# A change to a kernel

A Trainium2 kernel in raw Bass. Each change is traced through the code before it is run; then its result is given, and at the end why.

## The inputs

From the reference program:

~~~python
kernel_name = 'mk_recurrent_d1_jaxref_r4_062429'
_drawn_inputs = setup_inputs
def setup_inputs(seed: int=0):
    np.random.seed(seed)
    _w = jnp.asarray
    def _L0_attn_setup():
        import jax, jax.numpy as jnp
        import numpy as np
        DIM = 256
        NUM_HEADS = 16
        DIM_HEAD = DIM // NUM_HEADS
        NORM = DIM_HEAD ** (-0.5)
        key = jax.random.key(seed)
        k0, k1, k2, k3 = jax.random.split(key, 4)
        B, N = (2, 512)
        x = jax.random.normal(k0, (B, N, DIM), dtype=jnp.float32)
        Wq = jax.random.normal(k1, (NUM_HEADS, DIM_HEAD, DIM_HEAD), dtype=jnp.float32) * DIM_HEAD ** (-0.5)
        Wp = jax.random.normal(k2, (DIM, DIM), dtype=jnp.float32) * DIM ** (-0.5)
        bp = jax.random.normal(k3, (DIM,), dtype=jnp.float32) * 0.01
        return {'x': x, 'Wq': Wq, 'Wp': Wp, 'bp': bp}
    _L0_attn_in = _L0_attn_setup()
    def _L0_ffn_setup():
        import jax, jax.numpy as jnp
        import numpy as np
        import math
        BETA = 0.9
        THRESHOLD = 1.0
        NUM_STEPS = 5
        ALPHA = 2.0
        @jax.custom_vjp
        def spike_fn(u):
            return (u > 0).astype(u.dtype)
        def _spike_fwd(u):
            return (spike_fn(u), u)
        def _spike_bwd(u, g):
            s = jnp.pi / 2.0 * ALPHA * u
            return (g * (ALPHA / 2.0) / (1.0 + s * s),)
        spike_fn.defvjp(_spike_fwd, _spike_bwd)
        key = jax.random.key(seed)
        k1, k2, k3 = jax.random.split(key, 3)
        n_embd = 256
        x = jax.random.normal(k1, (4, 512, n_embd), dtype=jnp.float32)
        W_fc = jax.random.normal(k2, (4 * n_embd, n_embd), dtype=jnp.float32) / math.sqrt(n_embd)
        W_proj = jax.random.normal(k3, (n_embd, 4 * n_embd), dtype=jnp.float32) / math.sqrt(4 * n_embd)
        return {'x': x, 'W_fc': W_fc, 'W_proj': W_proj}
    _L0_ffn_in = _L0_ffn_setup()
    _d = {'L0_attn_x': _L0_attn_in['x'], 'L0_attn_Wq': _L0_attn_in['Wq'], 'L0_attn_Wp': _L0_attn_in['Wp'], 'L0_attn_bp': _L0_attn_in['bp'], 'L0_ffn_W_fc': _L0_ffn_in['W_fc'], 'L0_ffn_W_proj': _L0_ffn_in['W_proj']}
    _x0 = _d['L0_attn_x']
    _d['L0_attn_x'] = jax.random.normal(jax.random.fold_in(jax.random.key(seed), 1), (16, 1024, 256), dtype=_x0.dtype)
    del _x0
    return _d
def setup_inputs(seed=0):
    import zlib
    import numpy as np
    out = dict(_drawn_inputs(seed))
    spreads = {}
    factors = {'L0_attn_bp': 8.0}
    for name, (base, spread) in spreads.items():
        noise = np.random.default_rng([zlib.crc32(name.encode()), seed]).standard_normal(out[name].shape)
        drawn = base * np.exp(spread * noise) if base else spread * noise
        out[name] = jnp.asarray(drawn.astype(out[name].dtype))
    for name, factor in factors.items():
        out[name] = (out[name] * factor).astype(out[name].dtype)
    return out
~~~

## The kernel

This version passes the check below. Parts that the changes do not touch are left out, as marked.

~~~python
from contextlib import ExitStack
from concourse import mybir
FP32 = mybir.dt.float32
FP16 = mybir.dt.float16
BF16 = mybir.dt.bfloat16
INT32 = mybir.dt.int32
ALU = mybir.AluOpType
ACT = mybir.ActivationFunctionType
AX = mybir.AxisListType
B, N, D = 16, 1024, 256
H, DH = 16, 16
F = 4 * D
P = 128
TT = N // P
KD = D // P
KF = F // P
HALF = 512
NH = N // HALF
G = 4
NG = H // G
UNITS = NH * NG
STEPS = UNITS * TT
STRIP = P // G
ROUND = 2
LAG = 7
BLOCKS = {0: 3, 3: 4, 7: 3, 10: 3, 13: 3}
SHARE = [3, 4, 3, 3, 3]
TURNS = [(2 * TT * unit + at, length) for unit in range(UNITS) for at, length in BLOCKS.items()]
LAP = 2
BASES = (0, 64)
ROWS = 64 + 49
LN_EPS = 1e-5
BETA, THRESHOLD, SPIKE_STEPS = 0.9, 1.0, 5
QS = 1024.0
SCORE_SCALE = 4.0 / (QS * QS)
TWO_CROW = 0x6C006C00
CROW = 4096.0
SHIFT = 15.5
R2MAX = 130.0
XS = 1024.0
WS = 4096.0
HS = 64.0
RS = 1024.0
WMAX = 15.0
# ... lines 45 to 47 left out
    def count(y):
        mem, spikes = np.float32(0), 0
        for _ in range(SPIKE_STEPS):
            reset = np.float32(mem - np.float32(THRESHOLD) > 0)
            mem = np.float32(np.float32(np.float32(BETA) * mem) + y) - reset * np.float32(THRESHOLD)
            spikes += int(mem - np.float32(THRESHOLD) > 0)
        return spikes
# ... lines 55 to 62 left out
FC, Y, PROJ, XT, Q, C = "fc", "y", "proj", "xt", "q", "c"
COUNT = {FC: KF * NH, Y: TT // 2, PROJ: TT // 2, XT: KD * NH, Q: KD * NH, C: NH}
PREP = [(XT, k) for k in range(4)] + [(Q, k) for k in range(4)] + [(C, k) for k in range(2)]
TAIL = [(PROJ, k) for k in range(2, 4)]
BANK = {FC: [k % KF % 3 for k in range(16)], Y: [1, 2, 1, 2], PROJ: [2, 0, 2, 0], XT: [0, 0, 2, 0], Q: [1, 2, 0, 0], C: [1, 2]}
TERMS = ((0, 0), (0, 1), (1, 0))
PIECES = {FC: 6, Y: 48, PROJ: 12}
COLUMNS = {FC: 2, Y: 1, PROJ: 1}
PLAIN = [(XT, 2, 0, 0), (XT, 3, 1, 0), (Q, 0, 2, 0), (Q, 1, 3, 0), (Q, 2, 4, 0), (Q, 3, 4, -1), (C, 0, 5, 0), (C, 1, 6, 0)]
def prep_groups(exact):
    return [group for group in PREP if not (exact and group[0] == C)]
def prep_bank(n):
    return n % 3
def stretches(first, last):
    return (0, 0, 12, 29, 40) if first else (0, 9, 18, 27, 36) if last else (0, 9, 20, 30, 40)
def streams(first, last):
    early = [[(0, FC, k) for k in range(1, 8)] + [(-1, PROJ, 2), (-1, PROJ, 3)],
             [(0, FC, k) for k in range(8)] + [(-1, PROJ, 2)]]
    second = [[(0, Y, 0), (0, FC, 8), (0, Y, 1)], [(-1, PROJ, 3), (0, Y, 1), (0, Y, 0)]]
    if first:
        early = [[], []]
        second = [[(0, Y, 0), (0, Y, 1), (0, FC, 8)], [(0, Y, 1), (0, Y, 0), None]]
    return [(early, [12] * 9), (second, [48, 48, 12] if first else [60, 48]),
            ([[(0, FC, k) for k in range(9, 16)] + [(0, PROJ, 0), (0, PROJ, 1)], [(0, FC, k) for k in range(8, 16)] + [(0, PROJ, 0)]], [12] * 9),
            ([[(0, Y, 2), None if last else (1, FC, 0), (0, Y, 3)], [(0, PROJ, 1), (0, Y, 3), (0, Y, 2)]], [60, 48])]
def slot_starts(begin, end, lengths):
    share = [SHARE[i % len(BLOCKS)] for i in range(begin, end)]
    at, slot, starts = 0, begin, []
    for n, length in enumerate(lengths):
        upto = max(slot + 1, begin + round((at + length) / sum(lengths) * (end - begin)))
        own = share[slot - begin:upto - begin]
        starts += [(at + length * sum(own[:i]) / sum(own), slot + i) for i in range(upto - slot)]
        at, slot = at + length, upto
    return starts
def plan(first, last, exact):
    slots, ends = [[] for _ in TURNS], {}
    begins = stretches(first, last)
    for n, (pair, lengths) in enumerate(streams(first, last)):
        if not pair[0]:
            continue
        starts = slot_starts(begins[n], begins[n + 1], lengths)
        pieces = []
        for rows, groups in enumerate(pair):
            at = 0
            for group in groups:
                if group is None:
                    at += 12
                    continue
                kind = group[1]
                for i in range(PIECES[kind]):
                    pieces.append((at, rows, group, i))
                    at += COLUMNS[kind]
        opened = {pair[1][0]} if n != 1 or not first else set()
        for at, rows, group, i in sorted(pieces):
            kind = group[1]
            slot = [index for start, index in starts if start <= at + 1e-6][-1]
            own = [other for other in pieces if other[2] == group]
            later = group in opened or any(other[0] < at - COLUMNS[kind] * i for other in own if other[1] != rows)
            if exact:
                if i == PIECES[kind] - 1 and later:
                    slots[slot].append(group + (None, 0, True, True))
            else:
                slots[slot].append(group + (rows, i, not later, later))
            if i == PIECES[kind] - 1 and later:
                ends[group] = slot + 0.99
        if last:
            continue
        whole = []
        if n == 1:
            whole = [(XT, k, (8 if first else 11) + k) for k in range(2)]
        if n == 2:
            at = [[index for start, index in starts if 12 * half - 1e-6 <= start < 12 * half + 12 - 1e-6] for half in range(9)]
            whole = [(kind, k, at[half][which]) for kind, k, half, which in PLAIN]
        for kind, k, slot in whole:
            if not (exact and kind == C):
                slots[slot].append((1, kind, k, None, 0, True, True))
                ends[(1, kind, k)] = slot + 0.98
    if exact:
        for pieces in slots:
            pieces.sort(key=lambda piece: piece[2] if piece[1] == Y else 0)
    ahead = [(0, FC, k) for k in range(KF)] if first else []
    for group in ahead:
        ends[group] = -1.0 + 0.1 * group[2]
    return ahead, slots, ends
def placed(first, last, at):
    usual, own = stretches(False, False), stretches(first, last)
    n = max(n for n in range(4) if usual[n] <= at)
    return own[n] + (at - usual[n]) * (own[n + 1] - own[n]) / (usual[n + 1] - usual[n])
# ... lines 151 to 155 left out
        self.q_out = sem(f"{way}_q_out")
# ... lines 157 to 160 left out
        self.xhi_set = sem(f"{way}_xhi_set")
# ... lines 162 to 170 left out
        self.qhi_set = sem(f"{way}_qhi_set")
# ... lines 172 to 188 left out
        self.sq_set = sem(f"{way}_sq_set")
# ... lines 190 to 197 left out
        self.pe_done = {kind: sem(f"{way}_pe_{kind}") for kind in COUNT}
def build(nc, x, wq_t, wq_e, wp_s, bp, wfc_t, wfc_rows, wproj_t, consts, q_scratch, c_scratch, q_own_scratch,
# ... lines 200 to 204 left out
    with ctx:
        def sb(name, shape, dtype):
            return ctx.enter_context(nc.sbuf_tensor(name, shape, dtype))
        def sem(name):
            return ctx.enter_context(nc.semaphore(name))
# ... lines 210 to 226 left out
        q_hi = sb("q_hi", [P, KD, N], FP16)
# ... lines 228 to 235 left out
        NE = 4 * ROUND
# ... lines 237 to 245 left out
        def halves(tensor):
            flat = tensor[:, :, :].rearrange("p a b -> p (a b)").bitcast(FP16)
            return flat.rearrange("p (s a b) -> p s a b", s=2, a=tensor.shape[1])
        w_fc16, w_proj16, w_p16, h_t16, scaled_t16 = (halves(t) for t in (w_fc, w_proj, w_p, h_t, acc_t))
        xn_t16 = [halves(t) for t in xn_t]
# ... lines 251 to 264 left out
        scores = [ctx.enter_context(nc.psum_tensor(f"scores{i}", [P, 2, HALF], FP32)) for i in range(2)]
        acc = ctx.enter_context(nc.psum_tensor("acc", [P, HALF], FP32))
        aux = [ctx.enter_context(nc.psum_tensor(f"aux{i}", [P, HALF], FP32)) for i in range(3)]
# ... lines 268 to 283 left out
        bounded, general = Signals(sem, "bounded"), Signals(sem, "general")
        def wait(eng, semaphore, value):
            if not (isinstance(value, int) and value <= 0):
                eng.wait_ge(semaphore, value)
        def wait_apart(eng, semaphore, value):
            wait(eng, semaphore, value)
            eng.nop(nofuse=True)
        def emptied(s, kind, b, k):
            return {FC: (s.fc_taken, b * 16 + (k + 1)), Y: (s.y_set, b * 4 + (k + 1)), PROJ: (s.s_set, b * 4 + (k + 1)),
                    XT: (s.xnt_set, b * 4 + (k + 1)), Q: (s.qlo_set, b * 4 + (k + 1)), C: (s.c_set, b * 2 + (k + 1))}[kind]
        block = ctx.enter_context(nc.Block())
        def batches(eng, body):
            body(0, 0, True, False)
            with nc.Fori(1, B - LAP, LAP, engines=(eng.engine,), hint_back_edge=True) as b:
                for n in range(LAP):
                    body(b + n, (1 + n) % 2, False, False)
            body(B - 1, (B - 1) % 2, False, True)
        def in_general(eng, run):
            eng.wait_ge(bounded.out_done, B * 32)
            eng.wait_ge(flag_set, 1)
            beyond = eng.value_load(flag[0:1, 0:1], min_val=0, max_val=1)
            with eng.If(beyond > 0):
                run(general, True)
        @block.sync
        def _(sp):
# ... lines 309 to 321 left out
            def run(s, exact):
                stack_loads = 16 * (4 if exact else 14)
                def load_x(b):
                    wait_apart(sp, s.pe_done[XT], b * 4)
                    wait_apart(sp, s.vones_set, b * 4)
                    sp.dma_start(x_tok[:, :, :], x_v[b, :, :, :]).then_inc(s.x_in, 16)
                def store_q(b):
# ... lines 329 to 331 left out
                    if exact:
                        for k in range(KD):
                            sp.dma_start(q_own_scratch[8 * k:8 * k + 8, :, :], q_own[:, k, :]).then_inc(s.q_out, 16)
                        wait_apart(sp, s.q_out, b * 32 + 32)
                        return
                    for part, q in enumerate((q_hi, q_lo)):
                        for k in range(KD):
                            sp.dma_start(q_scratch[8 * k:8 * k + 8, part, :, :], q[:, k, :]).then_inc(s.q_out, 16)
                    sp.wait_ge(s.c_set, b * 2 + 2)
                    sp.dma_start(c_scratch, c_row[:, :]).then_inc(s.c_out, 16)
                    wait_apart(sp, s.q_out, b * 64 + 64)
                    wait_apart(sp, s.c_out, b * 16 + 16)
                def load_stack(b, g):
# ... lines 345 to 360 left out
                def store_out(b, half):
                    sp.wait_ge(s.comb_set, b * 4 + (2 * half + 2))
                    sp.dma_start(out_v[b, :, 4 * half:4 * half + 4, :], x_out[:, :, :]).then_inc(s.out_done, 16)
                def load_again(b, half):
                    wait(sp, s.out_done, b * 32 + 16 * half)
                    sp.dma_start(x_out[:, :, :], x_v[b, :, 4 * half:4 * half + 4, :]).then_inc(s.x_again, 16)
                def place_max(b):
                    sp.wait_ge(s.max_set, b * 129 + 129)
                    sp.dma_start(max_scratch, row_max_t).then_inc(s.max_out, 16)
                    wait_apart(sp, s.max_out, b * 16 + 16)
                    wait(sp, s.scored, b * 128)
                    for half in range(NH):
                        for odd, base in enumerate(BASES):
                            sp.dma_start(q_rows[half][base + 32:base + 33, :, :],
                                         max_scratch.rearrange("(a i w s t) n -> w s a i (t n)", a=1, w=2, i=H // 2, s=NH)[odd, half]) \
                                .then_inc(s.max_in, 16)
                def load_checks():
                    sp.wait_ge(s.pe_done[XT], B * 4)
                    sp.wait_ge(s.vones_set, B * 4)
                    sp.dma_start(fc_rows[:, :, :], wfc_rows.rearrange("(k p) d -> p k d", p=P)).then_inc(checks_in, 16)
                    sp.dma_start(proj_again[:, :, :], wproj_t).then_inc(checks_in, 16)
                def collect_bound():
                    sp.wait_ge(used_set, 12)
                    sp.dma_start(bound_scratch, used_most[:, :]).then_inc(flag_out, 16)
                    sp.wait_ge(flag_out, 16)
                    sp.dma_start(used_all, bound_scratch.rearrange("p a -> a p")).then_inc(flag_in, 16)
# ... lines 387 to 393 left out
                for g in range(NG):
                    load_stack(0, g)
                def body(b, parity, first, last):
                    if exact:
                        place_max(b)
# ... lines 399 to 423 left out
        def _(pe):
            def run(s, exact):
                def product(out, a, b, first=True, last=True):
                    for n, (x, y) in enumerate(TERMS):
                        ins = nc.tensor.matmul(out, a(x), b(y), start=first and n == 0, stop=last and n == 2)
                    return ins
                def half_piece(b, parity, kind, k, rows, i, begins, ends, bank):
                    here = slice(64 * rows, 64 * rows + 64)
                    x, y = TERMS[i % 3]
# ... lines 433 to 451 left out
                def half_ready(b, kind, k):
                    return s.half_done[kind], b * COUNT[kind] + (k + 1 - (KF if kind == FC else 0))
                def whole_group(b, parity, kind, k, bank):
                    half = k // KF if kind == FC else k // 2
                    cols = slice(half * HALF, (half + 1) * HALF)
# ... lines 457 to 497 left out
                    else:
                        pe.wait_ge(s.sq_set, b * 4 + (2 * k + 2))
                        for chunk in range(KD):
                            ins = nc.tensor.matmul(bank[0:H, :], head_sum[:, chunk, :], q_sq[:, chunk, k * HALF:(k + 1) * HALF],
                                                   start=chunk == 0, stop=chunk == KD - 1)
                    ins.then_inc(s.pe_done[kind], 1)
                def sums(b, at, upto):
                    while at < upto:
# ... lines 506 to 509 left out
                        if j == 0 and low == 0:
                            wait(pe, s.acct_set, b * 8 + unit)
                            if half == 0:
                                pe.wait_ge(s.vones_set, b * 4 + (g + 1))
# ... lines 514 to 538 left out
                def score(bank, head, half, j):
                    base, at = BASES[head % 2], head // 2
                    if not exact:
                        return nc.tensor.matmul(bank, key_stack[base:base + 49, at, j * P:(j + 1) * P],
                                                query_stack[base:base + 49, at, half * HALF:(half + 1) * HALF], start=True, stop=True)
                    nc.tensor.matmul(bank, q_rows[j // 4][base:base + DH, at, j % 4 * P:(j % 4 + 1) * P],
                                     q_rows[half][base:base + DH, at, :], start=True, stop=False)
                    return nc.tensor.matmul(bank, pick_max[base:base + 33, :], q_rows[half][base:base + 33, at, :], start=False, stop=True)
                def score_tile(b, tile):
                    unit, j = tile // (2 * TT), tile // 2 % TT
                    half, g = unit // NG, unit % NG
                    if tile % (2 * TT) == 0 and half == 0 and not exact:
                        pe.wait_ge(s.stack_in[g], b * 224 + 224)
                    wait(pe, s.exp_done, b * 128 + (tile - 1))
                    for n in range(2):
                        ins = score(scores[tile % 2][:, n, :], G * g + 2 * (tile % 2) + n, half, j)
                    ins.then_inc(s.scored, 1)
# ... lines 556 to 575 left out
                if exact:
                    pe.wait_ge(fold_again, 1)
                def body(b, parity, first, last):
                    ahead, slots, _ = plan(first, last, exact)
                    if exact:
                        wait(pe, s.exp_done, b * 128)
                        row_maxima(b)
                    if first:
# ... lines 584 to 588 left out
                    def bank_free(group):
                        offset, kind, k = group
                        bank = BANK[kind][k]
                        before, of, which = holder[bank]
                        pe.wait_ge(*emptied(s, of, b + before, which))
                        holder[bank] = group
                        return aux[bank]
                    def side(piece):
# ... lines 597 to 607 left out
                        if ends and i == 0:
                            pe.wait_ge(*half_ready(b + offset, kind, k))
                        ins = half_piece(b + offset, (parity + offset) % 2, kind, k, rows, i, begins, ends, bank)
                        if ends and i == PIECES[kind] - 1:
                            ins.then_inc(s.pe_done[kind], 1)
                        if begins and i == PIECES[kind] - 1:
                            ins.then_inc(s.half_done[kind], 1)
# ... lines 615 to 627 left out
                        score_tile(b, at + 1)
                        early = len(pieces) if length == 3 else len(pieces) * 3 // 5
                        for piece in pieces[:early]:
                            side(piece)
                        score_tile(b, at + 2)
                        for piece in pieces[early:]:
                            side(piece)
                        if length == 4:
                            score_tile(b, at + 3)
                batches(pe, body)
                sums(B - 1, 2 * STEPS - LAG, 2 * STEPS)
                for (kind, k), free in zip(TAIL, ((s.y_set, B * 4), (s.s_set, (B - 1) * 4 + 2))):
                    pe.wait_ge(*free)
                    whole_group(B - 1, (B - 1) % 2, kind, k, aux[BANK[kind][k]])
            run(bounded, False)
            in_general(pe, run)
        @block.scalar
        def _(act):
            def run(s, exact):
                def x_hi(k, bank):
                    chunk, half = k % 2, k // 2
                    act.wait_ge(s.pe_done[XT], k + 1)
                    nc.scalar.activation(xn_t16[0][:, 0, chunk, half * HALF:(half + 1) * HALF], bank[:, :], ACT.Copy,
                                         scale=XS).then_inc(s.xhi_set, 1)
                def tanh(b, k):
                    act.wait_ge(s.cnt_link, b * 20 + (k + 1) * 5)
                    nc.scalar.activation(y_sb[:, k % 2, :], cnt[:, k, :], ACT.Tanh, scale=0.5 / SPIKE_STEPS).then_inc(s.th_set, 1)
                if not exact:
                    act.wait_ge(wq_in, H * 16)
                    nc.scalar.activation(w_q16[:, 0, :, :], w_q[:, :, :], ACT.Copy, scale=WS).then_inc(wq_split, 1)
                if not exact:
                    for k in range(4):
                        x_hi(k, aux[prep_bank(k)])
                if not exact:
                    act.wait_ge(fc_staged, 16)
                    nc.scalar.activation(w_fc16[:, 0, :, :], fc_stage, ACT.Copy, scale=WS).then_inc(fc_split, 1)
                else:
                    act.wait_ge(folded, 2)
                    nc.scalar.activation(w_p[:, :, :], fold_bank, ACT.Copy).then_inc(fold_again, 1)
                def relu_ahead(k):
                    act.wait_ge(s.pe_done[FC], k + 1)
                    wait(act, s.h_set, k - 1)
                    nc.scalar.activation(r[:, k % 2, :], aux[BANK[FC][k]][:, :], ACT.Relu, scale=HS ** 0.5 / (XS * WS)).then_inc(s.relu_set, 1)
                if not exact:
                    act.wait_ge(folded, 1)
                    nc.scalar.activation(w_p16[:, 0, :, :], fold_bank, ACT.Copy, scale=WS).then_inc(wp_split, 1)
                    for k in range(KF):
                        relu_ahead(k)
                        if k == 1:
                            act.wait_ge(proj_staged, 16)
                            nc.scalar.activation(w_proj16[:, 0, :, :], proj_stage, ACT.Copy, scale=WS).then_inc(proj_split, 1)
                def body(b, parity, first, last):
                    tasks = [(0, 30), (1, 35)]
                    if not first:
                        tasks = [(-2, 4), (-1, 17)] + tasks
                    after = [(k, int(placed(first, last, turn))) for k, turn in tasks]
                    for turn, (at, length) in enumerate(TURNS):
                        for tile in range(at, at + length):
                            act.wait_ge(s.scored, b * 128 + (tile + 1))
                            wait(act, s.pv_done, b * 128 + (2 * ((tile - NE) // 2) + 2))
                            nc.scalar.activation(e[:, tile % NE, :, :], scores[tile % 2][:, :, :], ACT.Exp,
                                                 scale=4.0 if exact else SCORE_SCALE).then_inc(s.exp_done, 1)
                        for k, when in after:
                            if when == turn:
                                tanh(b - (k < 0), k % 4)
                batches(act, body)
                for k in range(2, 4):
                    tanh(B - 1, k)
            run(bounded, False)
            in_general(act, run)
        @block.vector
        def _(dve):
            nc.vector.memset(w_q[:, :, :], 0.0).then_inc(w_set, 1)
            nc.vector.memset(w_fold[:, :, :], 0.0).then_inc(w_set, 1)
            nc.vector.memset(minus_half[:, :], -0.5).then_inc(w_set, 1)
            nc.vector.memset(key_row[0], TWO_CROW).then_inc(key_row_set, 1)
            dve.wait_ge(const_in, 16)
            nc.vector.tensor_copy(head_sum[:, :, :], const[:, P:P + KD * H].rearrange("p (k h) -> p k h", k=KD)).then_inc(w_set, 1)
            nc.vector.memset(c_min[:, :], 0.0).then_inc(c_init, 1)
            nc.vector.memset(used[:, :], 0.0).then_inc(used_set, 1)
            def run(s, exact):
                def ln_stats(b, t):
                    if t == 0:
                        dve.wait_ge(s.x_in, b * 16 + 16)
                        wait(dve, s.xn_set, b * 8)
                    nc.vector.bn_stats(stats[:, t, :], x_tok[:, t, :]).then_inc(s.stat_set, 1)
                    if t == TT - 1:
                        wait_apart(dve, s.rstd_set, b)
                        wait_apart(dve, s.stat_set, b * 8 + 8)
                        for u in range(TT):
                            nc.vector.bn_aggr(mean_var[:, u, :], stats[:, u, :]).then_inc(s.aggr_set, 1)
                def ln_apply(b, t):
                    dve.wait_ge(s.rstd_set, b + 1)
                    nc.vector.tensor_scalar(x_tok[:, t, :], x_tok[:, t, :], mean_var[:, t, 0:1], rstd[:, t:t + 1],
                                            ALU.subtract, ALU.mult).then_inc(s.xn_set, 1)
                def q_split(b, k, bank):
                    chunk, half = k % 2, k // 2
                    cols = slice(half * HALF, (half + 1) * HALF)
                    dve.wait_ge(s.pe_done[Q], b * 4 + (k + 1))
                    if exact:
                        wait(dve, s.q_out, b * 32)
                        nc.vector.tensor_scalar(q_own[:, chunk, cols], bank[:, :], 1.0, None, ALU.mult).then_inc(s.qlo_set, 1)
                        return
                    wait(dve, s.q_out, b * 64)
                    wait(dve, s.sq_set, b * 4)
                    nc.vector.tensor_scalar(q_hi[:, chunk, cols], bank[:, :], QS / (XS * WS), None, ALU.mult).then_inc(s.qhi_set, 1)
                    dve.wait_ge(s.qhi_set, b * 4 + (k + 1))
                    nc.vector.scalar_tensor_tensor(q_lo[:, chunk, cols], bank[:, :], QS / (XS * WS), q_hi[:, chunk, cols],
                                                   ALU.mult, ALU.subtract).then_inc(s.qlo_set, 1)
                def c_rows(b, k, bank):
                    dve.wait_ge(s.pe_done[C], b * 2 + (k + 1))
                    wait(dve, s.c_out, b * 16)
                    wait(dve, s.min_set, b * 2)
                    nc.vector.tensor_scalar(c_row[:, k * HALF:(k + 1) * HALF], bank[0:H, :], -1.0 / CROW,
                                            -SHIFT * QS * QS / CROW, ALU.mult, ALU.add).then_inc(s.c_set, 1)
                    if k == NH - 1:
                        dve.wait_ge(s.c_set, b * 2 + 2)
                        nc.vector.tensor_reduce(c_min[:, 1:2], c_row[:, :], AX.X, ALU.min).then_inc(s.min_set, 1)
                        dve.wait_ge(s.min_set, b * 2 + 1)
                        nc.vector.tensor_tensor(c_min[:, 0:1], c_min[:, 0:1], c_min[:, 1:2], ALU.min).then_inc(s.min_set, 1)
                def x_split(b, parity, k, bank):
                    chunk, half = k % 2, k // 2
                    cols = slice(half * HALF, (half + 1) * HALF)
                    wait(dve, s.pe_done[FC], (b - 1) * 16)
                    dve.wait_ge(s.pe_done[XT], b * 4 + (k + 1))
                    if exact:
                        nc.vector.tensor_scalar(xn_t[parity][:, chunk, cols], bank[:, :], 1.0, None, ALU.mult).then_inc(s.xnt_set, 1)
                        return
                    nc.vector.tensor_scalar(xn_t16[parity][:, 0, chunk, cols], bank[:, :], XS, None, ALU.mult).then_inc(s.xhi_set, 1)
                    x_lo(b, parity, k, bank)
                def x_lo(b, parity, k, bank):
                    chunk, half = k % 2, k // 2
                    cols = slice(half * HALF, (half + 1) * HALF)
                    dve.wait_ge(s.xhi_set, b * 4 + (k + 1))
                    nc.vector.scalar_tensor_tensor(xn_t16[parity][:, 1, chunk, cols], bank[:, :], XS, xn_t16[parity][:, 0, chunk, cols],
                                                   ALU.mult, ALU.subtract).then_inc(s.xnt_set, 1)
                def y_out(b, k, bank):
                    wait(dve, s.gate_set, b * 4 + (k - 1))
                    dve.wait_ge(s.pe_done[Y], b * 4 + (2 * (k // 2) + 2))
                    nc.vector.tensor_scalar(y_sb[:, k % 2, :], bank[:, :], 1.0 if exact else 1.0 / (HS * WS), None, ALU.mult) \
                        .then_inc(s.y_set, 1)
                def split_lo(w16, stage, split):
                    dve.wait_ge(split, 1)
                    nc.vector.scalar_tensor_tensor(w16[:, 1, :, :], stage, WS, w16[:, 0, :, :],
                                                   ALU.mult, ALU.subtract).then_inc(split, 1)
                    dve.wait_ge(split, 2)
                def split_fold():
                    split_lo(w_p16, fold_bank, wp_split)
                    nc.vector.tensor_reduce(fold_range[:, 0:1], fold_bank, AX.XY, ALU.max).then_inc(used_set, 1)
                    nc.vector.tensor_reduce(fold_range[:, 1:2], fold_bank, AX.XY, ALU.min).then_inc(wp_split, 1)
                def relu(b, k, bank, ahead):
                    if not ahead:
                        dve.wait_ge(s.pe_done[FC], b * 16 + (k + 1))
                        wait(dve, s.h_set, b * 16 + (k - 1))
                        nc.vector.tensor_scalar(r[:, k % 2, :], bank[:, :], 0.0, 1.0 if exact else HS ** 0.5 / (XS * WS),
                                                ALU.max, ALU.mult).then_inc(s.relu_set, 1)
                    if exact:
                        return
                    wait(dve, s.pe_done[Y], b * 4 + (2 * (k // KF)))
                    dve.wait_ge(s.relu_set, b * 16 + (k + 1))
                    nc.vector.scalar_tensor_tensor(h_t16[:, 0, k % KF, :], bank[:, :], HS ** 0.5 / (XS * WS), r[:, k % 2, :],
                                                   ALU.mult, ALU.mult).then_inc(s.hhi_set, 1)
                def spikes(b, k, levels):
                    if levels[0] == 0:
                        dve.wait_ge(s.y_set, b * 4 + (k + 1))
                    link = b * 20 + k * 5
                    for n in levels:
                        if n == 0:
                            nc.vector.tensor_scalar(cnt[:, k, :], y_sb[:, k % 2, :], thresholds[0], None, ALU.is_ge).then_inc(s.cnt_link, 1)
                            continue
                        dve.wait_ge(s.cnt_link, link + n)
                        nc.vector.scalar_tensor_tensor(cnt[:, k, :], y_sb[:, k % 2, :], thresholds[n], cnt[:, k, :],
                                                       ALU.is_ge, ALU.add).then_inc(s.cnt_link, 1)
                def gate(b, k):
                    dve.wait_ge(s.th_set, b * 4 + (k + 1))
                    nc.vector.scalar_tensor_tensor(cnt[:, k, :], y_sb[:, k % 2, :], 1.0, cnt[:, k, :], ALU.add, ALU.mult).then_inc(s.gate_set, 1)
                def take_sums(b, unit):
                    wait(dve, s.scaled_set, b * 8 + unit)
                    if unit % 2 == 0:
                        wait(dve, s.res_set, b * 8 + unit)
                    dve.wait_ge(s.pv_done, b * 128 + (unit + 1) * 2 * TT)
                    nc.vector.transpose(acc_t[:, :, :].rearrange("p c r -> p (c r)"), acc[:, :]).then_inc(s.acct_set, 1)
                def normalise(b, unit):
                    own, sums = (slice(DH, STRIP), 0) if unit % 2 else (slice(0, DH), DH)
                    dve.wait_ge(s.acct_set, b * 8 + (unit + 1))
                    nc.vector.reciprocal(recip[:, :, :], acc_t[:, :, sums:sums + 1]).then_inc(s.recip_set, 1)
                    dve.wait_ge(s.recip_set, b * 8 + (unit + 1))
                    nc.vector.tensor_tensor(scaled_t[:, :, own], acc_t[:, :, own],
                                            recip[:, :, :].broadcast_to((P, HALF // STRIP, DH)), ALU.mult).then_inc(s.scaled_set, 1)
                def split_sums(b, pair):
                    wait(dve, s.pe_done[PROJ], (b - 1) * 4 + (2 * (pair // 2) + 2))
                    dve.wait_ge(s.scaled_set, b * 8 + (2 * pair + 2))
                    if exact:
                        nc.vector.transpose(res[:, pair // 2, pair % 2, :],
                                            scaled_t[:, :, :].rearrange("p c r -> p (c r)")).then_inc(s.res_set, 2)
                        return
                    nc.vector.tensor_scalar(scaled_t16[:, 0, :, :], scaled_t[:, :, :], RS, None, ALU.mult).then_inc(s.split_set, 1)
                    dve.wait_ge(s.split_set, b * 8 + (2 * pair + 1))
                    nc.vector.scalar_tensor_tensor(scaled_t16[:, 1, :, :], scaled_t[:, :, :], RS, scaled_t16[:, 0, :, :],
                                                   ALU.mult, ALU.subtract).then_inc(s.split_set, 1)
                def turn_sums(b, pair):
                    if exact:
                        return
                    dve.wait_ge(s.split_set, b * 8 + (2 * pair + 2))
                    for x in range(2):
                        nc.vector.transpose(res16[:, x, pair // 2, pair % 2, :],
                                            scaled_t16[:, x, :, :].rearrange("p c r -> p (c r)")).then_inc(s.res_set, 1)
                def add_bias(b, k, bank):
                    dve.wait_ge(s.pe_done[PROJ], b * 4 + (k + 1))
                    wait(dve, s.comb_set, b * 4 + k)
                    for t in range(2):
                        here = slice(t * D, (t + 1) * D)
                        if exact:
                            ins = nc.vector.tensor_tensor(s_b[:, here], bank[:, here], b_p[:, :], ALU.add)
                        else:
                            ins = nc.vector.scalar_tensor_tensor(s_b[:, here], bank[:, here], 1.0 / (RS * WS), b_p[:, :], ALU.mult, ALU.add)
                    ins.then_inc(s.s_set, 1)
                def combine(b, k):
                    dve.wait_ge(s.s_set, b * 4 + (k + 1))
                    dve.wait_ge(s.gate_set, b * 4 + (k + 1))
                    nc.vector.scalar_tensor_tensor(s_b[:, :], s_b[:, :], 0.5 / SPIKE_STEPS, cnt[:, k, :],
                                                   ALU.mult, ALU.mult).then_inc(s.comb_link, 1)
                    dve.wait_ge(s.comb_link, b * 4 + (k + 1))
                    dve.wait_ge(s.x_again, b * 32 + 16 * (k // 2 + 1))
                    tiles = slice(2 * (k % 2), 2 * (k % 2) + 2)
                    nc.vector.tensor_tensor(x_out[:, tiles, :], s_b[:, :].rearrange("p (t d) -> p t d", t=2),
                                            x_out[:, tiles, :], ALU.add).then_inc(s.comb_set, 1)
                def row_maxima(b):
                    wait(dve, s.max_t, b)
                    for i in range(H * TT):
                        dve.wait_ge(s.max_scored, b * 128 + (i + 1))
                        nc.vector.tensor_reduce(row_max[:, i // TT, i % TT:i % TT + 1],
                                                scores[i % 2][:, :, :].rearrange("p a n -> p (a n)"), AX.X, ALU.max) \
                            .then_inc(s.max_set, 1)
                    dve.wait_ge(s.max_t, b + 1)
                    wait(dve, s.max_out, b * 16)
                    nc.vector.tensor_scalar(row_max_t, scores[0][:, 0, 0:P], -1.0, None, ALU.mult).then_inc(s.max_set, 1)
                def reduce_bounds():
                    dve.wait_ge(squared, 3)
# ... lines 867 to 869 left out
                    dve.wait_ge(wp_split, 3)
                    nc.vector.scalar_tensor_tensor(used[:, 3:4], fold_range[:, 1:2], -1.0, fold_range[:, 0:1], ALU.mult, ALU.max).then_inc(used_set, 1)
                    dve.wait_ge(used_set, 6)
                    nc.vector.tensor_reduce(used[:, 0:1], row_norms[:, :], AX.X, ALU.max).then_inc(used_set, 1)
                    dve.wait_ge(used_set, 7)
                    nc.vector.tensor_scalar(used[:, 0:1], used[:, 0:1], 1.0 / W2MAX, None, ALU.mult).then_inc(used_set, 1)
                    nc.vector.tensor_scalar(used[:, 1:3], used[:, 1:3], 1.0 / (WMAX * WMAX), None, ALU.mult).then_inc(used_set, 1)
                    nc.vector.tensor_scalar(used[:, 3:4], used[:, 3:4], 1.0 / WMAX, None, ALU.mult).then_inc(used_set, 1)
                    dve.wait_ge(s.min_set, B * 2)
                    nc.vector.tensor_scalar(used[0:H, 4:5], c_min[:, 0:1], -CROW / (QS * QS * (R2MAX + SHIFT)), None, ALU.mult) \
# ... lines 880 to 882 left out
                def set_flag():
                    dve.wait_ge(flag_in, 16)
                    nc.vector.tensor_reduce(used_all[:, 0:1], used_all, AX.X, ALU.max).then_inc(flag_part, 1)
                    dve.wait_ge(flag_part, 1)
                    nc.vector.tensor_scalar(flag[:, :], used_all[:, 0:1], 1.0, None, ALU.is_gt).then_inc(flag_set, 1)
                if exact:
                    for base in BASES:
                        for stack in q_rows:
                            nc.vector.memset(stack[base:base + 33, :, :], 0.0).then_inc(cleared, 1)
                    nc.vector.memset(pick_max, 0.0).then_inc(cleared, 1)
                    dve.wait_ge(cleared, 5)
                    for base in BASES:
                        nc.vector.memset(pick_max[base + 32:base + 33, :], 1.0).then_inc(cleared, 1)
                for t in range(TT):
                    ln_stats(0, t)
                for t in range(TT):
                    ln_apply(0, t)
                if not exact:
                    dve.wait_ge(wq_split, 1)
                    nc.vector.scalar_tensor_tensor(w_q16[:, 1, :, :], w_q[:, :, :], WS, w_q16[:, 0, :, :],
                                                   ALU.mult, ALU.subtract).then_inc(wq_split, 1)
                for n, (kind, k) in enumerate(prep_groups(exact)):
                    bank = aux[prep_bank(n)]
                    if kind == XT and exact:
                        x_split(0, 0, k, bank)
                    if kind == XT and not exact:
                        x_lo(0, 0, k, bank)
                    if kind == Q:
                        q_split(0, k, bank)
                    if kind == C:
                        dve.wait_ge(c_init, 1)
                        c_rows(0, k, bank)
                if not exact:
                    split_lo(w_fc16, fc_stage, fc_split)
                def body(b, parity, first, last):
                    _, _, ends = plan(first, last, exact)
                    if exact:
                        row_maxima(b)
                    tasks = []
                    def usual(at):
                        return placed(first, last, at)
                    for (offset, kind, k), at in ends.items():
                        bank = aux[BANK[kind][k]]
                        if kind == FC:
                            tasks.append((at, relu, (b, k, bank, first and not exact and k < KF)))
                        if kind == Y and (last or k < 2):
                            tasks.append((at + 0.001 * k, y_out, (b, k, bank)))
                        if kind == PROJ:
                            tasks.append((usual(31.9) if offset == 0 and k == 1 else at + 0.005, add_bias, (b + offset, k, bank)))
                        if kind == XT:
                            tasks.append((at, x_split, (b + 1, 1 - parity, k, bank)))
                        if kind == Q:
                            tasks.append((at, q_split, (b + 1, k, bank)))
                        if kind == C:
                            tasks.append((at, c_rows, (b + 1, k, bank)))
                    if not first:
                        for k in range(2, 4):
                            tasks.append((0.001 * k, y_out, (b - 1, k, aux[BANK[Y][k]])))
                        tasks += [(usual(at), task, args) for at, task, args in (
                            (0.3, spikes, (b - 1, 2, (0, 1))), (3.3, spikes, (b - 1, 2, (2, 3, 4))), (5.6, gate, (b - 1, 2)),
                            (14.6, spikes, (b - 1, 3, (0, 1))), (15.6, spikes, (b - 1, 3, (2, 3, 4))), (18.6, gate, (b - 1, 3)),
                            (9.6, combine, (b - 1, 2)), (19.2, combine, (b - 1, 3)))]
                    tasks += [(usual(at), task, args) for at, task, args in (
                        (28.3, spikes, (b, 0, (0, 1))), (29.3, spikes, (b, 0, (2, 3, 4))), (31.7, gate, (b, 0)),
                        (32.3, spikes, (b, 1, (0, 1))), (33.3, spikes, (b, 1, (2, 3, 4))), (36.7, gate, (b, 1)),
                        (31.8, combine, (b, 0)), (36.8, combine, (b, 1)))]
                    if last:
                        for k in range(2, 4):
                            tasks.append((36.6 + (k - 2), spikes, (b, k, range(SPIKE_STEPS))))
                    if not last:
                        (stats_at, stats_by), (apply_at, apply_by) = ((2.0, 0.4), (5.4, 0.35)) if first else ((4.4, 0.55), (9.3, 0.5))
                        for t in range(TT):
                            tasks.append((stats_at + stats_by * t, ln_stats, (b + 1, t)))
                            tasks.append((apply_at + apply_by * t, ln_apply, (b + 1, t)))
                    elif not exact:
                        tasks.append((usual(17.0), reduce_bounds, ()))
                        tasks.append((usual(24.0), set_flag, ()))
# ... lines 960 to 962 left out
                    for unit in range(-1, UNITS - 1):
                        of, which = (b, unit) if unit >= 0 else (b - 1, UNITS - 1)
                        at = len(BLOCKS) * (unit + 1) + 1.4
                        if unit >= 0 or not first:
                            tasks.append((at, take_sums, (of, which)))
                            tasks.append((at + 0.01, normalise, (of, which)))
                            if which % 2:
                                wait_for = {-1: 1.1, 1: 0.8, 3: 3.4 if not last else 1.0, 5: 2.3}[unit]
                                tasks.append((at + wait_for, split_sums, (of, which // 2)))
                                tasks.append((at + wait_for + 0.01, turn_sums, (of, which // 2)))
                    for _, task, args in sorted(tasks, key=lambda task: task[0]):
                        task(*args)
# ... lines 975 to 987 left out
        def _(pool):
# ... lines 989 to 992 left out
            def run(s, exact):
                def inv_std(b):
                    wait(pool, s.xn_set, b * 8)
                    wait_apart(pool, s.aggr_set, b * 8 + 8)
                    nc.gpsimd.tensor_scalar(var_eps[:, :], mean_var[:, :, 1], LN_EPS, None, ALU.add).then_inc(s.veps_set, 1)
                    pool.wait_ge(s.veps_set, b + 1)
                    nc.gpsimd.tensor_tensor(rstd[:, :], var_eps[:, :], minus_half[:, :], ALU.pow).then_inc(s.rstd_set, 1)
                def square_q(b, k):
                    chunk, half = k % 2, k // 2
                    cols = slice(half * HALF, (half + 1) * HALF)
                    pool.wait_ge(s.qhi_set, b * 4 + (k + 1))
                    wait(pool, s.pe_done[C], b * 2)
                    nc.gpsimd.tensor_tensor(q_sq[:, chunk, cols], q_hi[:, chunk, cols], q_hi[:, chunk, cols], ALU.mult).then_inc(s.sq_set, 1)
                def place_v(b, g):
                    wait(pool, s.pv_done, (b - 1) * 128 + (NG + g + 1) * 2 * TT)
                    wait_apart(pool, s.xn_set, b * 8 + 8)
                    at = 16 * (g % 2)
                    nc.gpsimd.tensor_copy(v_ones[:, :, G * g:G * g + G, at:at + DH],
                                          x_tok[:, :, G * g * DH:(G * g + G) * DH].rearrange("p t (h e) -> p t h e", h=G)).then_inc(s.vones_set, 1)
                def square_h(b, k):
                    f = k % KF
                    pool.wait_ge(s.relu_set, b * 16 + (k + 1))
                    wait(pool, s.pe_done[Y], b * 4 + (2 * (k // KF)))
                    tile = r[:, k % 2, :]
                    if exact:
                        nc.gpsimd.tensor_tensor(h_t[:, f, :], tile, tile, ALU.mult).then_inc(s.h_set, 1)
                        return
                    wait(pool, s.h_set, b * 16 + k)
                    nc.gpsimd.tensor_tensor(r_squared[:, :], tile, tile, ALU.mult).then_inc(s.rsq_set, 1)
                    pool.wait_ge(s.hhi_set, b * 16 + (k + 1))
                    pool.wait_ge(s.rsq_set, b * 16 + (k + 1))
                    nc.gpsimd.tensor_tensor(h_t16[:, 1, f, :], r_squared[:, :], h_t16[:, 0, f, :], ALU.subtract).then_inc(s.h_set, 1)
                def square_weights():
                    pool.wait_ge(checks_in, 2 * 16)
                    pool.wait_ge(s.q_out, B * 64)
                    pool.wait_ge(s.sq_set, B * 4)
                    for squares, w in ((fc_rows[:, :, :], fc_rows[:, :, :]), (proj_again[:, :, :], proj_again[:, :, :]),
                                       (wq_squares, w_q[:, :, :].rearrange("p k f -> p (k f)"))):
                        nc.gpsimd.tensor_tensor(squares, w, w, ALU.mult).then_inc(squared, 1)
                pool.wait_ge(w_set, 3)
                inv_std(0)
# ... lines 1034 to 1036 left out
                for g in range(NG):
                    place_v(0, g)
                def body(b, parity, first, last):
                    _, _, ends = plan(first, last, exact)
                    tasks = []
# ... lines 1042 to 1056 left out
def kernel(L0_attn_x, L0_attn_Wq, L0_attn_Wp, L0_attn_bp, L0_ffn_W_fc, L0_ffn_W_proj):
# ... lines 1058 to 1077 left out
    args = {k: nc.dram_tensor(k, v.shape, FP32, kind="ExternalInput").ap() for k, v in arrays.items()}
    q_scratch = nc.dram_tensor("q_scratch", (H, 2, DH, N), FP16, kind="Internal").ap()
    c_scratch = nc.dram_tensor("c_scratch", (H, N), FP16, kind="Internal").ap()
    q_own_scratch = nc.dram_tensor("q_own_scratch", (H, DH, N), FP32, kind="Internal").ap()
    max_scratch = nc.dram_tensor("max_scratch", (P, P), FP32, kind="Internal").ap()
    bound_scratch = nc.dram_tensor("bound_scratch", (P, 1), FP32, kind="Internal").ap()
    out = nc.dram_tensor("out", (B, N, D), FP32, kind="ExternalOutput").ap()
# ... lines 1085 to 1089 left out
~~~

## The check

Each version is built for the chip and then run in the instruction-level simulator with its race detector on. The run must end, and the outputs must be finite and agree with the reference within bounds. A version can fail by a data race, a semaphore race, a deadlock, NaN or inf, wrong values, a read of memory that it has not written, or a refusal by the build. The simulator fills memory that was never written with NaN and refuses most reads of bytes that still belong to an earlier tile.

## Change 1, to the kernel above

~~~diff
--- before.py
+++ after.py
@@ -649,6 +649,19 @@
                     act.wait_ge(s.pe_done[XT], k + 1)
                     nc.scalar.activation(xn_t16[0][:, 0, chunk, half * HALF:(half + 1) * HALF], bank[:, :], ACT.Copy,
                                          scale=XS).then_inc(s.xhi_set, 1)
+                def x_hi_next(b, parity, k, bank):
+                    chunk, half = k % 2, k // 2
+                    wait(act, s.pe_done[FC], (b - 1) * 16)
+                    act.wait_ge(s.pe_done[XT], b * 4 + (k + 1))
+                    nc.scalar.activation(xn_t16[parity][:, 0, chunk, half * HALF:(half + 1) * HALF], bank[:, :], ACT.Copy,
+                                         scale=XS).then_inc(s.xhi_set, 1)
+                def q_hi_next(b, k, bank):
+                    chunk, half = k % 2, k // 2
+                    act.wait_ge(s.q_out, b * 64)
+                    act.wait_ge(s.sq_set, b * 4)
+                    act.wait_ge(s.pe_done[Q], b * 4 + (k + 1))
+                    nc.scalar.activation(q_hi[:, chunk, half * HALF:(half + 1) * HALF], bank[:, :], ACT.Copy,
+                                         scale=QS / (XS * WS)).then_inc(s.qhi_set, 1)
                 def tanh(b, k):
                     act.wait_ge(s.cnt_link, b * 20 + (k + 1) * 5)
                     nc.scalar.activation(y_sb[:, k % 2, :], cnt[:, k, :], ACT.Tanh, scale=0.5 / SPIKE_STEPS).then_inc(s.th_set, 1)
@@ -681,12 +694,20 @@
                     if not first:
                         tasks = [(-2, 4), (-1, 17)] + tasks
                     after = [(k, int(placed(first, last, turn))) for k, turn in tasks]
+                    _, _, ends = plan(first, last, exact)
                     for turn, (at, length) in enumerate(TURNS):
                         for tile in range(at, at + length):
                             act.wait_ge(s.scored, b * 128 + (tile + 1))
                             wait(act, s.pv_done, b * 128 + (2 * ((tile - NE) // 2) + 2))
                             nc.scalar.activation(e[:, tile % NE, :, :], scores[tile % 2][:, :, :], ACT.Exp,
                                                  scale=4.0 if exact else SCORE_SCALE).then_inc(s.exp_done, 1)
+                            if tile != at + length - 2 or exact:
+                                continue
+                            for (offset, kind, k), end in ends.items():
+                                if int(end) == turn and kind == XT:
+                                    x_hi_next(b + 1, 1 - parity, k, aux[BANK[kind][k]])
+                                if int(end) == turn and kind == Q:
+                                    q_hi_next(b + 1, k, aux[BANK[kind][k]])
                         for k, when in after:
                             if when == turn:
                                 tanh(b - (k < 0), k % 4)
@@ -720,17 +741,19 @@
                     dve.wait_ge(s.rstd_set, b + 1)
                     nc.vector.tensor_scalar(x_tok[:, t, :], x_tok[:, t, :], mean_var[:, t, 0:1], rstd[:, t:t + 1],
                                             ALU.subtract, ALU.mult).then_inc(s.xn_set, 1)
-                def q_split(b, k, bank):
+                def q_split(b, k, bank, first):
                     chunk, half = k % 2, k // 2
                     cols = slice(half * HALF, (half + 1) * HALF)
-                    dve.wait_ge(s.pe_done[Q], b * 4 + (k + 1))
                     if exact:
+                        dve.wait_ge(s.pe_done[Q], b * 4 + (k + 1))
                         wait(dve, s.q_out, b * 32)
                         nc.vector.tensor_scalar(q_own[:, chunk, cols], bank[:, :], 1.0, None, ALU.mult).then_inc(s.qlo_set, 1)
                         return
-                    wait(dve, s.q_out, b * 64)
-                    wait(dve, s.sq_set, b * 4)
-                    nc.vector.tensor_scalar(q_hi[:, chunk, cols], bank[:, :], QS / (XS * WS), None, ALU.mult).then_inc(s.qhi_set, 1)
+                    if first:
+                        dve.wait_ge(s.pe_done[Q], k + 1)
+                        nc.vector.tensor_scalar(q_hi[:, chunk, cols], bank[:, :], QS / (XS * WS), None, ALU.mult).then_inc(s.qhi_set, 1)
+                    else:
+                        wait(dve, s.q_out, b * 64)
                     dve.wait_ge(s.qhi_set, b * 4 + (k + 1))
                     nc.vector.scalar_tensor_tensor(q_lo[:, chunk, cols], bank[:, :], QS / (XS * WS), q_hi[:, chunk, cols],
                                                    ALU.mult, ALU.subtract).then_inc(s.qlo_set, 1)
@@ -748,12 +771,11 @@
                 def x_split(b, parity, k, bank):
                     chunk, half = k % 2, k // 2
                     cols = slice(half * HALF, (half + 1) * HALF)
-                    wait(dve, s.pe_done[FC], (b - 1) * 16)
-                    dve.wait_ge(s.pe_done[XT], b * 4 + (k + 1))
                     if exact:
+                        wait(dve, s.pe_done[FC], (b - 1) * 16)
+                        dve.wait_ge(s.pe_done[XT], b * 4 + (k + 1))
                         nc.vector.tensor_scalar(xn_t[parity][:, chunk, cols], bank[:, :], 1.0, None, ALU.mult).then_inc(s.xnt_set, 1)
                         return
-                    nc.vector.tensor_scalar(xn_t16[parity][:, 0, chunk, cols], bank[:, :], XS, None, ALU.mult).then_inc(s.xhi_set, 1)
                     x_lo(b, parity, k, bank)
                 def x_lo(b, parity, k, bank):
                     chunk, half = k % 2, k // 2
@@ -908,7 +930,7 @@
                     if kind == XT and not exact:
                         x_lo(0, 0, k, bank)
                     if kind == Q:
-                        q_split(0, k, bank)
+                        q_split(0, k, bank, True)
                     if kind == C:
                         dve.wait_ge(c_init, 1)
                         c_rows(0, k, bank)
@@ -932,7 +954,7 @@
                         if kind == XT:
                             tasks.append((at, x_split, (b + 1, 1 - parity, k, bank)))
                         if kind == Q:
-                            tasks.append((at, q_split, (b + 1, k, bank)))
+                            tasks.append((at, q_split, (b + 1, k, bank, False)))
                         if kind == C:
                             tasks.append((at, c_rows, (b + 1, k, bank)))
                     if not first:
~~~

### Trace

1. Hunks in order.
 - ACT gains `x_hi_next`: reads an `aux` bank, writes `xn_t16[parity][:, 0, ...]`, waits on `pe_done[FC]` and `pe_done[XT]`, increments `xhi_set`.
 - ACT gains `q_hi_next`: reads an `aux` bank, writes `q_hi`, waits on `q_out`, `sq_set`, `pe_done[Q]`, increments `qhi_set`.
 - ACT `body` calls both after the Exp of tile `at + length - 2`, in the turn `int(end)`.
 - DVE `q_split` takes `first`. The later batches lose the hi write and the waits on `pe_done[Q]` and `sq_set`.
 - DVE `x_split` loses its hi write, and both waits when not exact.
 - Two call sites pass `True` / `False`.

2. Names and operands. `ends` keys are triples such as `(1, XT, 0)`, so `for (offset, kind, k), end` unpacks. `int(-1.0 + 0.1k)` may give 0, but only for FC keys. XT and Q ends are slot + 0.98, so `int` gives the slot. The last body has no such keys because of `if last: continue`. ACT may read fp32 PSUM and write fp16 SBUF. The Trainium skill page on ScalarE activation LUTs says copy is in every table set. The result is the same quantity as before, and lo is subtracted from whatever hi holds, so a rounding difference cancels. Values close.

3. Increments of `xhi_set`. Prep: ACT gives 1..4. Batch 1: ACT gives 5..8, and DVE `x_lo(1, ...)` waits for 4 + (k+1). A middle batch 6 gives 25..28 and the last gives 61..64. All increments now come from ACT, in FIFO order.

4. Increments of `qhi_set`. Prep: DVE gives 1..4; ACT gives 5 onward. Can ACT's increment meet a Pool or DVE wait meant for 1..4? `q_hi_next(1, 0)` first has `act.wait_ge(s.sq_set, 4)`. Pool's fourth `square_q` increments it only after its `qhi_set` wait for 4, and `q_out` 64 follows the stores. `sq_set` 4 needs `qhi_set` 4, so every DVE increment precedes ACT's fifth. No mixed wait.

5. WAR on `q_hi`. Readers for batch b: Pool squares, DVE lo subtraction, SP stores. Before batch b+1, ACT waits for `q_out >= (b+1)*64` and `sq_set >= (b+1)*4`. The stores read q_hi and q_lo; the exact `qlo_set` wait is in a left-out part of `store_q`. For DVE's own reading there is also printed code: PE's bank reuse waits on `qlo_set` through `emptied`. Q banks are 1, 2, 0, 0, each reused before the next batch's Q, so `pe_done[Q]` already follows the old lo subtraction. Closed.

6. WAR on `xn_t16`. `x_hi_next(b+1)` waits for `pe_done[FC] >= b*16`, all FC of batch b-1, the earlier user of that parity. For b+1 = 1 the value is 0 and is skipped; buffer 1 is then fresh except for possible staging aliases, whose lines are left out. Would an alias of `fc_stage` or `proj_stage` matter? The weights' split waits on PE are left out, but the ahead FC matmuls use `w_fc16` and Y uses `w_proj16`, and both Y(0) and FC are issued before XT in slot 8. Products that need these weights complete before XT, as the Trainium skill says matmuls complete in program order. No printed line makes a conflict.

7. Dropped waits on DVE. `x_lo` reads the bank and writes `xn_t16[:, 1]` with only `xhi_set >= b*4 + k+1`. ACT's increment comes after `pe_done[XT]` and the FC wait, so both orders hold through it. `q_split(False)` keeps `q_out` for q_lo, and `qhi_set` carries `pe_done[Q]`. Exact keeps its own direct waits.

8. PSUM collisions. The Trainium skill's PSUM page makes even two readers on one bank and quadrant a collision. ACT reads the bank; DVE's lo instruction reads it only after ACT's increment. PE rewrites it after `xnt_set` or `qlo_set`, both DVE increments behind ACT's read. An older holder's DVE reader finished before PE wrote, by `bank_free`. `scores` and `acc` are other banks. Closed.

9. Deadlock, ordinary slot. Length 3: PE issues `score_tile(b, at+1)`, then all pieces, then at+2. ACT stops after Exp(at+1) and waits for a group whose pieces precede score at+2. ACT could not have run Exp(at+2) earlier anyway. Length 4: PE issues at+2, then `pieces[early:]`, then at+3. The whole group is appended last and `len*3//5 < len`, so it is after at+2; ACT stops after Exp(at+2). No score that ACT needs is behind the group.

10. Two whole groups in one slot? Usual body, n = 2, slots 20 to 30: half boundaries are 21, 22, 23, 24, 26, so half 4 has slots 24 and 25; Q2 and Q3 are apart. First body, 12 to 29 with 17 slots: 14, 16, 18, 20, 21, so half 4 has only slot 20. `at[4][0]` and `at[4][-1]` are both 20, and both groups use bank 0. PE's Q3 waits for `qlo_set` 7, which needs DVE's lo of Q2, which now needs ACT.

11. Following step 10. Turn 20 has at = 64, length 3. PE issues score 65, then Q2, then waits for bank 0. ACT reaches Exp(65), which needs `scored` 66 and `pv_done` 2*((65-8)//2)+2 = 58. The lines issuing `sums` in the turn are left out, but no `sums` stands from `score_tile(b, at + 1)` to the turn's end, so this turn's sums precede the pieces. With LAG 7 they run from 57 to 60, which covers 58. ACT then runs Q2's hi, as `ends` has Q2 before Q3. DVE sorts stably, Q2 first. PE gets bank 0, does Q3, ACT takes Q3, then Exp(66). Score 66 waits only for Exp(64). No cycle.

12. Other waits in ACT. Are `q_out` and `sq_set` for batch b already there? PE's score waits for `stack_in`, loaded from `q_scratch` after `wait_apart(sp, s.q_out, b*64+64)`, and the C groups of batch b needed all squares. Both are complete before batch b's first scores. `pe_done[FC]` for b-1 finished in that batch.

13. Tanh. DVE `gate` waits for `th_set`, given after the turn's tiles. ACT's last Exp of the turn was already behind the pieces, so the new stop postpones no tanh past a PE event it did not follow. In exact mode `continue` skips the new calls, and `general` keeps the old scheme.

14. Weighing. The riskiest new access is ACT's write of `q_hi` for the next batch, closed by `act.wait_ge(s.q_out, b * 64)` and `act.wait_ge(s.sq_set, b * 4)`. The riskiest schedule is first-body slot 20, closed by placing the calls before the last Exp of the turn. What remains rests on left-out staging aliases and side order. The forecast is a pass.

Verdict before the run: it passes the check (chance of passing: 89 in 100).

### Result

The version passed the check. It also gave the right result on a Trainium2 chip.

## Why change 1 passed

A near version deadlocked:

~~~text
DeadlockException: Deadlock detected!
simulate(): machine quiescent with 6 timeline(s) still parked — deadlock:
  Core 0: DVE waits for ACT, ACT waits for PE, PE waits for DVE.
  The program has branches, so an instruction said to be still to come may never run.
  Core 0: DVE is stuck at I-20504 (TensorScalarPtr, kernel.py:756): bounded_qhi_set (Sem142) is 6 and must be >= 7. ACT I-16127 (Activation, kernel.py:663) would add 1, but comes 3 instructions after I-16122, where ACT is stuck; 9 more instructions would add to it.
[cut]
~~~

From that version to this one:

~~~diff
--- before.py
+++ after.py
@@ -702,9 +702,11 @@
                             nc.scalar.activation(e[:, tile % NE, :, :], scores[tile % 2][:, :, :], ACT.Exp,
                                                  scale=4.0 if exact else SCORE_SCALE).then_inc(s.exp_done, 1)
-                        for (offset, kind, k), end in ends.items():
-                            if not exact and int(end) == turn and kind == XT:
-                                x_hi_next(b + 1, 1 - parity, k, aux[BANK[kind][k]])
-                            if not exact and int(end) == turn and kind == Q:
-                                q_hi_next(b + 1, k, aux[BANK[kind][k]])
+                            if tile != at + length - 2 or exact:
+                                continue
+                            for (offset, kind, k), end in ends.items():
+                                if int(end) == turn and kind == XT:
+                                    x_hi_next(b + 1, 1 - parity, k, aux[BANK[kind][k]])
+                                if int(end) == turn and kind == Q:
+                                    q_hi_next(b + 1, k, aux[BANK[kind][k]])
                         for k, when in after:
                             if when == turn:
~~~

The tightest place is turn 20 of the first body. There `half` 4, counted from 0, of the stretch `n == 2` holds a single slot, 20, so `PLAIN` puts Q2 and Q3 both in it, and both use bank 0 (`Q: [1, 2, 0, 0]`). Before Q3, PE waits in `bank_free` for `qlo_set` 7. DVE's low part of Q2 waits for `qhi_set` 7, which ACT now gives. Turn 20 has `length` 3, from tile 64, and PE issues all side pieces before `score_tile(b, at + 2)`, tile 66.

`if tile != at + length - 2 or exact:` makes ACT take Q2's high part after Exp(65), while PE has yet to issue score 66. Bank 0 is then freed and Q3 follows.

The near version ran the loop after the turn's last tile, so ACT needed score 66 first. Its message matches: `bounded_qhi_set` is 6 (4 from the preparation, then Q0 and Q1 of batch 1) and must be 7, and ACT's increment lies 3 instructions beyond where ACT is stuck. The PE wait is not printed; it is likely `qlo_set` 7. In a turn of 4 tiles the group is issued after score `at + 2`, again the tile ACT has just handled. The deciding rule, that no engine may wait for work queued behind the event it withholds, comes from the code and the message.

The trace in hindsight. The forecast was right. Steps 10 and 11 decided it: the shared slot 20, the shared bank 0, and the hook after Exp(65). One step is false. Step 6 says "both Y(0) and FC are issued before XT in slot 8" and "Products that need these weights complete before XT". In the first body Y(0)'s second half covers positions 48 to 96, slots 5 to 10, and FC 8 begins at 96, in slot 11; slot 8 starts near 73. The alias doubt there rested on left-out lines; the passing run, race detector on, found no such race. Step 11's span of `sums` from 57 to 60 also rested on left-out lines, and so did part of step 5, on `store_q`. The run ended, so no such stall occurred.

To carry over. When a PSUM read moves to another engine in a kernel with interleaved queues, find any slot where two groups share one bank, and check that the new reader is reached before that engine needs an event which the producer issues after the second group.
